# A change to a kernel

A Trainium2 kernel in Tile. Each change is traced through the code before it is run; then its result is given, and at the end why.

## The inputs

From the reference program:

~~~python
kernel_name = 'mk_xattn_seq_d1_seqx_r4_088bf2'
_drawn_inputs = setup_inputs
def setup_inputs(seed: int=0):
    np.random.seed(seed)
    _w = jnp.asarray
    def _rec_inputs():
        import jax
        import jax.numpy as jnp
        _rk = jax.random.key(seed)
        x = -0.000719 + 1.001 * jax.random.normal(jax.random.fold_in(_rk, 1), (8, 112, 320), jnp.float32)
        _lenS = 112 - jax.random.randint(jax.random.fold_in(_rk, 7), (8,), 0, max(1, 112 // 4) + 1, jnp.int32)
        _lenS2 = 375 - jax.random.randint(jax.random.fold_in(_rk, 8), (8,), 0, max(1, 375 // 4) + 1, jnp.int32)
        _ctx_2048P = jax.random.normal(jax.random.fold_in(_rk, 11), (8, 16, 512), jnp.float32)
        _ctx_2048c = jax.random.dirichlet(jax.random.fold_in(_rk, 511), 0.3 * jnp.ones((16,), jnp.float32), (8, 375))
        _ctx_2048t = jnp.einsum('bsk,bkd->bsd', _ctx_2048c, _ctx_2048P)
        _ctx_2048t = _ctx_2048t * jax.lax.rsqrt(jnp.mean(jnp.square(_ctx_2048t)) + 1e-12) * 0.953939
        ctx_2048 = 0.00257118 + 0.99863 * (_ctx_2048t + 0.3 * jax.random.normal(jax.random.fold_in(_rk, 611), (8, 375, 512), jnp.float32))
        fside_S_0 = jax.random.uniform(jax.random.fold_in(_rk, 12), (112,), jnp.float32, 0.0, 0.999706)
        return (x, ctx_2048, fside_S_0)
    x, ctx_2048, fside_S_0 = _rec_inputs()
    def _L0_xattn_setup():
        import jax, jax.numpy as jnp
        import numpy as np
        HEADS = 20
        NUM_TOKENS = 4
        IP_SCALE = 1.0
        SEM_SCALE = 0.5
        RESCALE = 1.0
        EPS = 1e-12
        def _l2norm(x, axis=-1):
            n = jnp.sqrt(jnp.sum(x * x, axis=axis, keepdims=True))
            return x / jnp.maximum(n, EPS)
        key = jax.random.key(seed)
        ks = jax.random.split(key, 10)
        B, S, C = (2, 256, 320)
        T, E = (81, 512)
        inp = {'hidden_states': jax.random.normal(ks[0], (B, S, C), jnp.float32), 'encoder_hidden_states': jax.random.normal(ks[1], (B, T, E), jnp.float32), 'spatial_mask': jax.random.uniform(ks[2], (S,), jnp.float32), 'W_q': jax.random.normal(ks[3], (C, C), jnp.float32) * C ** (-0.5), 'W_k': jax.random.normal(ks[4], (E, C), jnp.float32) * E ** (-0.5), 'W_v': jax.random.normal(ks[5], (E, C), jnp.float32) * E ** (-0.5), 'W_k_ip': jax.random.normal(ks[6], (E, C), jnp.float32) * E ** (-0.5), 'W_v_ip': jax.random.normal(ks[7], (E, C), jnp.float32) * E ** (-0.5), 'W_out': jax.random.normal(ks[8], (C, C), jnp.float32) * C ** (-0.5), 'b_out': jnp.zeros((C,), jnp.float32)}
        return inp
    _L0_xattn_all = _L0_xattn_setup()
    _L0_xattn_in = {k: v for k, v in _L0_xattn_all.items() if k in ('W_q', 'W_k', 'W_v', 'W_k_ip', 'W_v_ip', 'W_out', 'b_out')}
    del _L0_xattn_all
    return {'x': x, 'ctx_2048': ctx_2048, 'fside_S_0': fside_S_0, 'L0_xattn_W_q': _L0_xattn_in['W_q'], 'L0_xattn_W_k': _L0_xattn_in['W_k'], 'L0_xattn_W_v': _L0_xattn_in['W_v'], 'L0_xattn_W_k_ip': _L0_xattn_in['W_k_ip'], 'L0_xattn_W_v_ip': _L0_xattn_in['W_v_ip'], 'L0_xattn_W_out': _L0_xattn_in['W_out'], 'L0_xattn_b_out': _L0_xattn_in['b_out']}
def setup_inputs(seed=0):
    import zlib
    import numpy as np
    out = dict(_drawn_inputs(seed))
    spreads = {'L0_xattn_b_out': (0.0, 0.1)}
    factors = {}
    for name, (base, spread) in spreads.items():
        noise = np.random.default_rng([zlib.crc32(name.encode()), seed]).standard_normal(out[name].shape)
        drawn = base * np.exp(spread * noise) if base else spread * noise
        out[name] = jnp.asarray(drawn.astype(out[name].dtype))
    for name, factor in factors.items():
        out[name] = (out[name] * factor).astype(out[name].dtype)
    return out
~~~

## The kernel

This version passes the check below.

~~~python
from contextlib import ExitStack
import concourse.bass as bass
import concourse.tile as tile
from concourse import mybir
from concourse.masks import make_identity
from concourse._compat import with_exitstack
F32 = mybir.dt.float32
AF = mybir.ActivationFunctionType
ALU = mybir.AluOpType
AX = mybir.AxisListType
HEADS = 20
NIP = 4
SEM_SCALE = 0.5
EPS = 1e-12
@with_exitstack
def kernel_body(
    ctx: ExitStack,
    tc: tile.TileContext,
    x: bass.AP,
    ehs: bass.AP,
    smask: bass.AP,
    w_q: bass.AP,
    w_k: bass.AP,
    w_v: bass.AP,
    w_k_ip: bass.AP,
    w_v_ip: bass.AP,
    w_out: bass.AP,
    b_out: bass.AP,
    out: bass.AP,
):
    nc = tc.nc
    P = 128
    B, S, C = x.shape
    T, E = ehs.shape[1:]
    H = HEADS
    D = C // H
    TT = T - NIP
    NT = (T + P - 1) // P
    TP = NT * P
    NE = E // P
    HC = P // D
    NC = (C + P - 1) // P
    CP = NC * P
    RG = 32
    HN = H * NIP
    VW = NIP + 1 + D
    UW = TT + VW
    UV = UW - D
    SCALE = D ** -0.5
    N = B * NIP
    GROUP = 4
    NG = H // GROUP
    BLK = TP // RG
    QN = P // RG
    WC = [UW - c * P for c in range(NT)]
    OFF = [QN * sum(WC[:c]) for c in range(NT)]
    UCOL = QN * sum(WC)
    GCOL = [sum(UV - k * P for k in range(c)) for c in range(NT + 1)]
    assert (H, D, NC, NT, P) == (20, 16, 3, 3, 128) and RG == 2 * D
    groups = [[i * HC + 2 * a + r for a in range(GROUP)] for i in range(2) for r in range(2)]
    groups.append([2 * HC + a for a in range(GROUP)])
    const = ctx.enter_context(tc.tile_pool(name="const", bufs=1))
    io = ctx.enter_context(tc.tile_pool(name="io", bufs=2))
    work = ctx.enter_context(tc.tile_pool(name="work", bufs=2))
    small = ctx.enter_context(tc.tile_pool(name="small", bufs=3))
    dram = ctx.enter_context(tc.tile_pool(name="dram", bufs=2, space=bass.MemoryType.DRAM))
    ps_qd = ctx.enter_context(tc.tile_pool(name="ps_qd", bufs=4, space=bass.MemoryType.PSUM))
    ps_sc = ctx.enter_context(tc.tile_pool(name="ps_sc", bufs=2, space=bass.MemoryType.PSUM))
    ps_mm = ctx.enter_context(tc.tile_pool(name="ps_mm", bufs=2, space=bass.MemoryType.PSUM))
    def bank(name, spare=False):
        if spare:
            return ps_sc.tile([P, 512], F32, tag="sc", name=name)
        return ps_mm.tile([P, 512], F32, tag="mm", name=name)
    engines = {mybir.EngineType.PE, mybir.EngineType.SP, mybir.EngineType.DVE}
    ctx.enter_context(tc.manual_schedule(engines=engines))
    prologue = ctx.enter_context(ExitStack())
    prologue.enter_context(tc.manual_schedule())
    x_sb = const.tile([S, B, C], F32, tag="x_sb", name="x_sb")
    wq_sb = const.tile([P, NC, CP], F32, tag="wq_sb", name="wq_sb")
    wk_sb = const.tile([P, NE, CP], F32, tag="wk_sb", name="wk_sb")
    wv_sb = const.tile([P, NE, C], F32, tag="wv_sb", name="wv_sb")
    wip = work.tile([P, UCOL], F32, tag="u", name="wip")
    wkip_sb = wip[:, : NE * CP].rearrange("p (e f) -> p e f", f=CP)
    wvip_sb = wip[:, NE * CP : NE * (CP + C)].rearrange("p (e f) -> p e f", f=C)
    wo_sb = const.tile([P, NC, C], F32, tag="wo_sb", name="wo_sb")
    ip_sb = const.tile([N, E], F32, tag="ip_sb", name="ip_sb")
    sm_sb = const.tile([S, 1], F32, tag="sm_sb", name="sm_sb")
    bias_sb = const.tile([S, C], F32, tag="bias_sb", name="bias_sb")
    FULL = C // P
    REST = C - FULL * P
    def load_channels(eng, t, w):
        eng.dma_start(t[:, :FULL, :C], w[: FULL * P, :].rearrange("(i p) f -> p i f", p=P))
        eng.dma_start(t[:REST, FULL, :C], w[FULL * P :, :])
    def load_embed(eng, t, w):
        eng.dma_start(t[:, :, :C], w.rearrange("(e p) f -> p e f", p=P))
    def spread(eng, t):
        v = t[:, :, FULL * P :].rearrange("p k (a r d) -> p k a r d", r=2, d=D)
        for a in (3, 2, 1):
            eng.tensor_copy(v[:, :, a, 0, :], v[:, :, a // 2, a % 2, :])
        eng.memset(v[:, :, :, 1, :], 0.0)
    def load_ctx(b):
        ct = io.tile([P, NT, E], F32, tag="ct", name=f"ct_{b}")
        for c in range(NT):
            rows = min(P, T - c * P)
            some = rows - rows % 16
            nc.sync.dma_start(ct[:some, c, :], ehs[b, c * P : c * P + some, :])
            if some < rows:
                nc.sync.dma_start(ct[some:rows, c, :], ehs[b, c * P + some : c * P + rows, :])
        return ct
    loaded = {0: load_ctx(0)}
    nc.scalar.dma_start(ip_sb, ehs[:, TT:, :])
    nc.scalar.dma_start(x_sb[:, 0, :], x[0])
    load_channels(nc.scalar, wq_sb, w_q)
    load_embed(nc.sync, wk_sb, w_k)
    wv_in = work.tile([P, BLK, P], F32, tag="xgT", name="wv_in")
    wv_in = wv_in.rearrange("p j k -> p (j k)")[:, : NE * C].rearrange("p (e f) -> p e f", f=C)
    load_embed(nc.sync, wv_in, w_v)
    ident = const.tile([P, P], F32, tag="ident", name="ident")
    make_identity(nc, ident)
    nc.gpsimd.memset(wq_sb[REST:, FULL, :], 0.0)
    half = const.tile([P, P], F32, tag="half", name="half")
    nc.gpsimd.memset(half, 1.0)
    for q in range(QN):
        nc.gpsimd.memset(half[q * RG : (q + 1) * RG, q * RG : (q + 1) * RG], 0.5)
    hmask = const.tile([P, HC], F32, tag="hmask", name="hmask")
    nc.vector.tensor_reduce(
        hmask, ident.rearrange("p (h d) -> p h d", d=D), AX.X, ALU.add
    )
    nc.vector.tensor_scalar_mul(hmask, hmask, SCALE)
    emask = const.tile([P, 2], F32, tag="emask", name="emask")
    nc.vector.tensor_reduce(
        emask, hmask.rearrange("p (g r) -> p r g", r=2), AX.X, ALU.add
    )
    ug = const.tile([P, GCOL[NT]], F32, tag="ug", name="ug")
    for c in range(NT):
        nc.gpsimd.memset(ug[:, GCOL[c + 1] - 1 : GCOL[c + 1]], 1.0)
    NX = 2
    x_ring = []
    for i in range(NX):
        xt = const.tile([P, QN, TP], F32, tag=f"xg_{i}", name=f"xg_{i}")
        nc.gpsimd.memset(xt, 0.0)
        x_ring.append(xt)
    attn_ring = []
    for i in range(2):
        attn_ring.append(const.tile([S, CP], F32, tag=f"attn_{i}", name=f"attn_{i}"))
    def more_constants():
        nc.gpsimd.memset(wo_sb[REST:, FULL, :], 0.0)
        for at in attn_ring:
            nc.gpsimd.memset(at[:, C:], 0.0)
    ipT = const.tile([P, NE, N], F32, tag="ipT", name="ipT")
    ipnT = const.tile([P, NE, N], F32, tag="ipnT", name="ipnT")
    kipb = const.tile([P, NC, B, HC, NIP], F32, tag="kipb", name="kipb")
    vipd = dram.tile([N, C], F32, tag="vipd", name="vipd", bufs=1)
    def order_values():
        wv_by = wv_sb.rearrange("p e (a g d) -> p e a g d", g=NG, d=D)
        for i in range(FULL):
            nc.vector.tensor_copy(
                wv_by[:, :, :, 2 * i : 2 * i + 2, :],
                wv_in[:, :, i * P : (i + 1) * P].rearrange("p e (a r d) -> p e a r d", r=2, d=D),
            )
        nc.vector.tensor_copy(
            wv_by[:, :, :, 2 * FULL, :],
            wv_in[:, :, FULL * P :].rearrange("p e (a d) -> p e a d", d=D),
        )
    def normalised_prompts():
        sq = work.tile([N, E], F32, tag="ipn", name="ipsq", bufs=1)
        ss = small.tile([N, 1], F32, tag="ipss", name="ipss", bufs=1)
        nc.vector.tensor_tensor_reduce(
            out=sq, in0=ip_sb, in1=ip_sb, scale=1.0, scalar=0.0, op0=ALU.mult, op1=ALU.add,
            accum_out=ss,
        )
        nc.vector.tensor_scalar_max(ss, ss, EPS * EPS)
        rn = small.tile([N, 1], F32, tag="iprn", name="iprn", bufs=1)
        nc.scalar.activation(rn, ss, AF.Sqrt)
        nc.vector.reciprocal(rn, rn)
        ipn = work.tile([N, E], F32, tag="ipn", name="ipn", bufs=1)
        nc.vector.tensor_scalar(ipn, ip_sb, rn, 0.5, op0=ALU.mult, op1=ALU.mult)
        yield
        for src, dst, n in ((ipn, ipnT, "n"), (ip_sb, ipT, "r")):
            ps = bank(f"ps_ipT{n}")
            for e in range(NE):
                nc.tensor.transpose(
                    ps[:, e * N : (e + 1) * N], src[:, e * P : (e + 1) * P], ident[:N, :N]
                )
            nc.vector.tensor_copy(
                dst, ps[:, : NE * N].rearrange("p (e n) -> p e n", n=N)
            )
        yield
    def prompt_projections():
        for i in range(NC):
            ps = bank(f"ps_kip{i}")
            for e in range(NE):
                nc.tensor.matmul(
                    ps[:, :N],
                    wkip_sb[:, e, i * P : (i + 1) * P],
                    ipT[:, e, :],
                    start=(e == 0),
                    stop=(e == NE - 1),
                )
            kip = work.tile([P, N], F32, tag="kip", name=f"kip_{i}")
            nc.scalar.copy(kip, ps[:, :N])
            nc.vector.tensor_tensor(
                kipb[:, i],
                kip.rearrange("p (b n) -> p b n", n=NIP).unsqueeze(2).to_broadcast([P, B, HC, NIP]),
                hmask.unsqueeze(1).unsqueeze(3).to_broadcast([P, B, HC, NIP]),
                ALU.mult,
            )
            yield
        ps = bank("ps_vip")
        for e in range(NE):
            nc.tensor.matmul(
                ps[:N, :C], ipT[:, e, :], wvip_sb[:, e, :], start=(e == 0), stop=(e == NE - 1)
            )
        vip = work.tile([N, C], F32, tag="vip", name="vip", bufs=1)
        nc.scalar.copy(vip, ps[:N, :C])
        yield
        nc.sync.dma_start(vipd, vip)
        yield
    queries = {}
    pairs = [[0]] + [list(range(b, min(b + 2, B))) for b in range(1, B, 2)]
    def project_queries(bs):
        n = len(bs)
        xT = work.tile([P, NC, 2 * S], F32, tag="xT", name=f"xT_{bs[0]}", bufs=1)
        qT = work.tile([P, NC, 2 * S], F32, tag="qT", name=f"qT_{bs[0]}", bufs=2)
        qm = work.tile([P, NC, 2, 2 * S], F32, tag="qm", name=f"qm_{bs[0]}", bufs=2)
        for j, b in enumerate(bs):
            queries[b] = (qT, qm, j)
        nc.gpsimd.memset(xT[REST:, FULL, :], 0.0)
        for i in range(NC):
            cn = min(P, C - i * P)
            ps = bank(f"ps_x_{bs[0]}_{i}", spare=bs[0] > 1 and i == 0)
            for j, b in enumerate(bs):
                nc.tensor.transpose(
                    ps[:cn, j * S : (j + 1) * S], x_sb[:, b, i * P : i * P + cn], ident[:S, :S]
                )
            nc.scalar.copy(xT[:cn, i, : n * S], ps[:cn, : n * S])
            yield
        for i in range(NC):
            ps = bank(f"ps_q_{bs[0]}_{i}")
            for j in range(NC):
                nc.tensor.matmul(
                    ps[:, : n * S],
                    wq_sb[:, j, i * P : (i + 1) * P],
                    xT[:, j, : n * S],
                    start=(j == 0),
                    stop=(j == NC - 1),
                )
            for r in range(2 if i < FULL else 1):
                nc.vector.tensor_scalar_mul(
                    qm[:, i, r, : n * S], ps[:, : n * S], emask[:, r : r + 1]
                )
            nc.scalar.copy(qT[:, i, : n * S], ps[:, : n * S])
            yield
    st = {}
    def load_next(b):
        if 2 <= b < B:
            loaded[b] = load_ctx(b)
    def begin(b):
        s = st[b] = dict(ct=loaded.pop(b))
        s["ctxT"] = work.tile([P, NE, TP], F32, tag="ctxT", name=f"ctxT_{b}")
        nc.gpsimd.memset(s["ctxT"][:, :, T:], 0.0)
        s["kT"] = work.tile([P, NC, TT], F32, tag="kT", name=f"kT_{b}")
        s["ud"] = dram.tile([P, GCOL[NT]], F32, tag="ud", name=f"ud_{b}")
        s["vext"] = work.tile([P, NT, GROUP, NG, D], F32, tag="vext", name=f"vext_{b}", bufs=1)
        s["vd"] = dram.tile([TP, C], F32, tag="vd", name=f"vd_{b}")
        s["u"] = work.tile([P, UCOL], F32, tag="u", name=f"u_{b}")
        s["vr"] = work.tile([P, BLK, NG, D], F32, tag="vr", name=f"vr_{b}")
        s["ipl"] = work.tile([S, H, NIP], F32, tag="ipl", name=f"ipl_{b}")
        s["ss"] = work.tile([S, H], F32, tag="ss", name=f"ss_{b}")
        s["pvs"] = work.tile([S, H, VW], F32, tag="pvs", name=f"pvs_{b}")
        s["vip"] = work.tile([S, NIP, H, D], F32, tag="vipb", name=f"vip_{b}")
    def region(b, c):
        w = WC[c]
        return st[b]["u"][:, OFF[c] : OFF[c] + QN * w].rearrange("p (q w) -> p q w", w=w)
    def transposed_context(b):
        begin(b)
        s = st[b]
        ct, ctxT = s["ct"], s["ctxT"]
        for c in range(NT):
            rows = min(P, TT - c * P)
            ps = bank(f"ps_c_{b}_{c}", spare=b > 1 and c == 2)
            for e in range(NE):
                nc.tensor.transpose(
                    ps[:, e * P : e * P + rows],
                    ct[:rows, c, e * P : (e + 1) * P],
                    ident[:rows, :rows],
                )
            o = ctxT[:, :, c * P : c * P + rows]
            i = ps.rearrange("p (e t) -> p e t", t=P)[:, :, :rows]
            if c % 2 and b < 2:
                nc.vector.tensor_copy(o, i)
            else:
                nc.scalar.copy(o, i)
            yield
    def gram(b):
        ctxT = st[b]["ctxT"]
        nc.gpsimd.tensor_copy(ctxT[:, :, TT:T], ipnT[:, :, b * NIP : (b + 1) * NIP])
        for c in range(NT):
            t0 = c * P
            k = min(P, TT - t0)
            ps = bank(f"ps_g_{b}_{c}")
            for e in range(NE):
                nc.tensor.matmul(
                    ps[:, : T - t0],
                    ctxT[:, e, t0 : t0 + P],
                    ctxT[:, e, t0:T],
                    start=(e == 0),
                    stop=(e == NE - 1),
                )
            g = ug[:, GCOL[c] : GCOL[c] + T - t0]
            nc.scalar.mul(g, ps[:, : T - t0], 2.0)
            nc.gpsimd.tensor_tensor(g[:, :k], g[:, :k], half[:, :k], ALU.mult)
            yield
    def gram_to_dram(b, c0=0, c1=NT):
        cols = slice(GCOL[c0], GCOL[c1])
        nc.sync.dma_start(st[b]["ud"][:, cols], ug[:, cols])
    def gram_to_groups(b, chunks):
        s = st[b]
        for c in chunks:
            for a in range(GROUP):
                nc.sync.dma_start(
                    region(b, c)[a * RG : (a + 1) * RG, :, : UV - c * P],
                    s["ud"][:, GCOL[c] : GCOL[c + 1]].rearrange("(q i) t -> i q t", i=RG),
                )
    def keys(b):
        s = st[b]
        for i in range(NC):
            ps = bank(f"ps_k_{b}_{i}")
            for e in range(NE):
                nc.tensor.matmul(
                    ps[:, :TT],
                    wk_sb[:, e, i * P : (i + 1) * P],
                    s["ctxT"][:, e, :TT],
                    start=(e == 0),
                    stop=(e == NE - 1),
                )
            nc.scalar.copy(s["kT"][:, i, :], ps[:, :TT])
            yield
    def values(b):
        s = st[b]
        ctxT, vext = s["ctxT"], s["vext"]
        for c in range(NT):
            ps = bank(f"ps_v_{b}_{c}")
            for e in range(NE):
                nc.tensor.matmul(
                    ps[:, :C],
                    ctxT[:, e, c * P : (c + 1) * P],
                    wv_sb[:, e, :],
                    start=(e == 0),
                    stop=(e == NE - 1),
                )
            nc.scalar.copy(vext[:, c].rearrange("p a g d -> p (a g d)"), ps[:, :C])
            yield
    def values_to_dram(b, eng):
        eng.dma_start(
            st[b]["vd"].rearrange("(c p) x -> p c x", p=P),
            st[b]["vext"].rearrange("p c a g d -> p c (a g d)"),
        )
    def values_to_groups(b, eng):
        s = st[b]
        w = NG * D
        for a in range(GROUP):
            eng.dma_start(
                s["vr"][a * RG : (a + 1) * RG].rearrange("p j g d -> p j (g d)"),
                s["vd"][:, a * w : (a + 1) * w].rearrange("(j i) x -> i j x", i=RG),
            )
    def prompt_values(b):
        nc.sync.dma_start(
            st[b]["vip"].rearrange("p n h d -> p (n h d)"),
            vipd[b * NIP : (b + 1) * NIP, :].rearrange("n c -> (n c)").partition_broadcast(S),
        )
    def placed(b, g):
        s = st[b]
        for c in range(NT):
            nc.gpsimd.tensor_copy(
                region(b, c)[:, :, UV - c * P :], s["vr"][:, c * QN : (c + 1) * QN, g, :]
            )
    def prompt_logits(b):
        s = st[b]
        qT, _, j = queries[b]
        ps = bank(f"ps_ip_{b}")
        for i in range(NC):
            heads = slice(0, HC, 1) if i < FULL else slice(0, HC, 2)
            hn = min(HC, H - i * HC)
            nc.tensor.matmul(
                ps[:S, i * HC * NIP : (i * HC + hn) * NIP],
                qT[:, i, j * S : (j + 1) * S],
                kipb[:, i, b, heads, :],
                start=True,
                stop=True,
            )
        nc.scalar.copy(s["ipl"], ps[:S, :HN].rearrange("p (h n) -> p h n", n=NIP))
        yield
    def scores(b, g, a):
        s = st[b]
        _, qm, j = queries[b]
        i, r = g // 2, g % 2
        ps = ps_sc.tile([P, 512], F32, tag="sc", name=f"ps_s_{b}_{g}_{a}")
        nc.tensor.matmul(
            ps[:S, :TT],
            qm[a * RG : (a + 1) * RG, i, r, j * S : (j + 1) * S],
            s["kT"][a * RG : (a + 1) * RG, i, :],
            start=True,
            stop=True,
        )
        s["sc", g, a] = ps
    def probabilities(b, g, a):
        s = st[b]
        ps = s.pop(("sc", g, a))
        nmx = small.tile([S, 1], F32, tag="nmx", name=f"nmx_{b}_{g}_{a}", bufs=4)
        nc.vector.tensor_reduce(nmx, ps[:S, :TT], AX.X, ALU.max, negate=True)
        if a == 0:
            s["p", g] = work.tile([S, GROUP, TT], F32, tag="p", name=f"p_{b}_{g}", bufs=3)
        p = s["p", g][:, a, :]
        nc.scalar.activation(p, ps[:S, :TT], AF.Exp, bias=nmx)
        xg = x_ring[(b * NG + g) % NX]
        nc.sync.dma_start(
            xg[a * RG : a * RG + S // QN, :, :TT], p
        )
    def transposed(b, g):
        xg = x_ring[(b * NG + g) % NX]
        xT = work.tile([P, BLK, P], F32, tag="xgT", name=f"xgT_{b}_{g}")
        nc.vector.transpose(
            xT.rearrange("p j (k q) -> p q j k", q=QN),
            xg.rearrange("p q (j k) -> p q j k", k=RG),
        )
        st[b]["xT", g] = xT
    def multiplied(b, g):
        s = st[b]
        xT = s.pop(("xT", g))
        banks = []
        for a in range(GROUP):
            if b == B - 1 and (g * GROUP + a) % 6 >= 4:
                banks.append(bank(f"ps_qd_{b}_{g}_{a}"))
            else:
                banks.append(ps_qd.tile([P, 512], F32, tag="qd", name=f"ps_qd_{b}_{g}_{a}"))
        for j in range(BLK):
            c, q = j // QN, j % QN
            for a in range(GROUP):
                nc.tensor.matmul(
                    banks[a][:S, j * RG : UW],
                    xT[a * RG : (a + 1) * RG, j, :S],
                    region(b, c)[a * RG : (a + 1) * RG, q, q * RG :],
                    start=(j == 0),
                    stop=(j == BLK - 1),
                )
            yield
        s["qd", g] = banks
    def reduced(b, g):
        s = st[b]
        for a, (h, ps) in enumerate(zip(groups[g], s.pop(("qd", g)))):
            nc.scalar.copy(s["pvs"][:, h, :], ps[:S, TT:UW])
            junk = small.tile([S, TT], F32, tag="junk", name=f"junk_{b}_{h}", bufs=1)
            nc.vector.tensor_tensor_reduce(
                out=junk,
                in0=ps[:S, :TT],
                in1=s["p", g][:, a, :],
                scale=1.0,
                scalar=0.0,
                op0=ALU.mult,
                op1=ALU.add,
                accum_out=s["ss"][:, h : h + 1],
            )
        del s["p", g]
    def finish(b, heads=(0, H), eng=None, late=False):
        s = st[b]
        eng = eng or nc.gpsimd
        h0, h1 = heads
        n = h1 - h0
        part = slice(h0, h1)
        def sm(name):
            return small.tile([S, H], F32, tag=name, name=f"{name}_{b}_{h0}", bufs=2)[:, :n]
        def sm4(name):
            return small.tile([S, H, NIP], F32, tag=name, name=f"{name}_{b}_{h0}", bufs=2)[:, :n]
        def over_ip(t):
            return t.unsqueeze(2).to_broadcast([S, n, NIP])
        pvs = s["pvs"][:, part]
        if not late:
            s["xb"] = work.tile([S, C], F32, tag="xb", name=f"xb_{b}", bufs=1)
            nc.gpsimd.tensor_tensor(s["xb"], x_sb[:, b, :], bias_sb, ALU.add)
        z = sm("z")
        nc.vector.tensor_copy(z, pvs[:, :, NIP])
        z2 = sm("z2")
        nc.vector.scalar_tensor_tensor(z2, z, EPS * EPS, z, ALU.mult, ALU.mult)
        rn = sm("rn")
        nc.vector.tensor_tensor(rn, s["ss"][:, part], z2, ALU.max)
        nc.scalar.activation(rn, rn, AF.Sqrt)
        nc.vector.reciprocal(rn, rn)
        zr = sm("zr")
        nc.vector.reciprocal(zr, z)
        attn = attn_ring[b % 2]
        ah = attn[:, :C].rearrange("p (h d) -> p h d", d=D)[:, part]
        eng.tensor_tensor(
            ah, pvs[:, :, NIP + 1 :], zr.unsqueeze(2).to_broadcast([S, n, D]), ALU.mult
        )
        fu = sm4("fu")
        nc.vector.tensor_tensor(fu, pvs[:, :, :NIP], over_ip(rn), ALU.mult)
        nc.vector.scalar_tensor_tensor(fu, fu, SEM_SCALE, s["ipl"][:, part], ALU.mult, ALU.add)
        mx = sm("mx")
        nc.vector.tensor_reduce(mx, fu, AX.X, ALU.max)
        nc.vector.tensor_tensor(fu, fu, over_ip(mx), ALU.subtract)
        ex = sm4("ex")
        nc.scalar.activation(ex, fu, AF.Exp)
        yield
        sx = sm("sx")
        nc.vector.tensor_reduce(sx, ex, AX.X, ALU.add)
        rx = sm("rx")
        nc.vector.reciprocal(rx, sx)
        nc.vector.tensor_scalar_mul(rx, rx, sm_sb)
        w = sm4("w")
        nc.vector.tensor_tensor(w, ex, over_ip(rx), ALU.mult)
        wv = work.tile([S, NIP, H, D], F32, tag="wv", name=f"wv_{b}_{h0}", bufs=1)[:, :, :n]
        eng.tensor_tensor(
            wv,
            s["vip"][:, :, part],
            w.rearrange("p h n -> p n h").unsqueeze(3).to_broadcast([S, NIP, n, D]),
            ALU.mult,
        )
        eng.tensor_tensor(wv[:, :2], wv[:, :2], wv[:, 2:], ALU.add)
        eng.tensor_tensor(ah, ah, wv[:, 0], ALU.add)
        eng.tensor_tensor(ah, ah, wv[:, 1], ALU.add)
        yield
        i0, i1 = h0 * D // P, -(-h1 * D // P)
        ps = bank(f"ps_a_{b}_{h0}")
        for i in range(i0, i1):
            nc.tensor.transpose(
                ps[:, i * S : (i + 1) * S], attn[:, i * P : (i + 1) * P], ident[:S, :S]
            )
        aT = work.tile([P, NC, S], F32, tag="aT", name=f"aT_{b}_{h0}")
        nc.scalar.copy(
            aT[:, i0:i1], ps[:, i0 * S : i1 * S].rearrange("p (i s) -> p i s", s=S)
        )
        yield
        if not late:
            s["o"] = bank(f"ps_o_{b}", spare=b < B - 1)
        ps = s["o"]
        for i in range(i0, i1):
            nc.tensor.matmul(
                ps[:S, :C], aT[:, i, :], wo_sb[:, i, :], start=(i == 0), stop=(i == NC - 1)
            )
        if h1 < H:
            yield
            return
        ob = work.tile([S, C], F32, tag="ob", name=f"ob_{b}", bufs=1)
        nc.vector.tensor_tensor(ob, ps[:S, :C], s["xb"], ALU.add)
        yield
        nc.sync.dma_start(out[b], ob)
        del st[b]
        yield
    def drain(*gens):
        for gen in gens:
            for _ in gen:
                pass
    LEAD = 2
    steps = [(b, g) for b in range(B) for g in range(NG)]
    gens = {}
    def run(key, make, pieces=1):
        if key not in gens:
            gens[key] = make()
        for _ in range(pieces):
            next(gens[key], None)
    def between(b, g):
        nb = b + 1
        new = nb < B
        later = [bs for bs in pairs if bs[0] == (nb if b == 0 else nb + 1)]
        if g == 0:
            if b == 0:
                run(("pp",), None)
            if new:
                run(("g", nb), lambda: gram(nb), 3)
            if b > 0:
                run(("f", b - 1), lambda: finish(b - 1))
        if g == 1:
            if new:
                run(("v", nb), lambda: values(nb), 2)
            run(("t", b), lambda: prompt_logits(b))
            if b > 0:
                run(("f", b - 1), None)
        if g == 2 and new:
            run(("v", nb), None)
            run(("k", nb), lambda: keys(nb))
        if g == 3:
            if new:
                run(("k", nb), None, 2)
            if b > 0:
                run(("f", b - 1), None)
        if g == 4:
            if nb + 1 < B:
                run(("c", nb + 1), lambda: transposed_context(nb + 1), 3)
            if b > 0:
                run(("f", b - 1), None)
        if b == 0 and g in (1, 2) or b > 0 and g == 4:
            for bs in later:
                run(("q", bs[0]), lambda: project_queries(bs), 3 if b == 0 else 6)
    prompts = normalised_prompts()
    context = transposed_context(0)
    products = gram(0)
    next(prompts)
    next(context)
    next(context)
    next(prompts)
    next(context)
    order_values()
    for c in range(NT):
        next(products)
        gram_to_dram(0, c, c + 1)
    load_embed(nc.sync, wkip_sb, w_k_ip)
    loaded[1] = load_ctx(1)
    spread(nc.gpsimd, wq_sb)
    spread(nc.gpsimd, wk_sb)
    drain(project_queries(pairs[0]))
    run(("k", 0), lambda: keys(0))
    gram_to_groups(0, range(NT))
    for a in (0, 1):
        scores(0, 0, a)
        probabilities(0, 0, a)
    run(("v", 0), lambda: values(0))
    for a in (2, 3):
        scores(0, 0, a)
        probabilities(0, 0, a)
    run(("v", 0), None, 2)
    values_to_dram(0, nc.scalar)
    for a in (0, 1):
        scores(0, 1, a)
        probabilities(0, 1, a)
    run(("k", 0), None)
    for a in (2, 3):
        scores(0, 1, a)
        probabilities(0, 1, a)
    values_to_groups(0, nc.scalar)
    transposed(0, 0)
    run(("k", 0), None)
    spread(nc.gpsimd, wkip_sb)
    load_embed(nc.sync, wvip_sb, w_v_ip)
    nc.sync.dma_start(x_sb[:, 1:5, :], x[1:5].rearrange("b s c -> s b c"))
    load_channels(nc.sync, wo_sb, w_out)
    nc.sync.dma_start(sm_sb, smask.unsqueeze(1))
    nc.sync.dma_start(bias_sb, b_out.partition_broadcast(S))
    nc.sync.dma_start(x_sb[:, 5:, :], x[5:].rearrange("b s c -> s b c"))
    drain(transposed_context(1))
    run(("pp",), prompt_projections, 3)
    placed(0, 0)
    more_constants()
    prologue.close()
    for n, (b, g) in enumerate(steps):
        coming = steps[n + LEAD] if n + LEAD < len(steps) else None
        for j, _ in enumerate(multiplied(b, g)):
            at = {0: (0, 1), 4: (2, 3)}.get(j, ())
            for a in at if coming else ():
                scores(*coming, a)
                probabilities(*coming, a)
            if j == 2 and n + 1 < len(steps):
                transposed(*steps[n + 1])
        reduced(b, g)
        if n + 1 < len(steps):
            placed(*steps[n + 1])
        new = b + 1 < B
        if g == 0 and b > 1:
            run(("f", b - 2), None)
        if new:
            if g == 1:
                gram_to_dram(b + 1)
                load_next(b + 2)
            elif g == 2:
                gram_to_groups(b + 1, (0, 1))
            elif g == 3:
                gram_to_groups(b + 1, (2,))
                values_to_dram(b + 1, nc.sync)
        if g == 1 and b == 0:
            run(("pp",), None)
        if g == 2:
            prompt_values(b)
        between(b, g)
        if g == 3 and new:
            values_to_groups(b + 1, nc.sync)
        if g == 3 and not new:
            first = finish(b, (0, FULL * HC))
            next(first)
            next(first)
    run(("f", B - 2), None)
    drain(first)
    drain(finish(B - 1, (FULL * HC, H), nc.vector, late=True))
_INS = [
    "x",
    "ctx_2048",
    "fside_S_0",
    "L0_xattn_W_q",
    "L0_xattn_W_k",
    "L0_xattn_W_v",
    "L0_xattn_W_k_ip",
    "L0_xattn_W_v_ip",
    "L0_xattn_W_out",
    "L0_xattn_b_out",
]
_OUTS = [((8, 112, 320), "float32")]
def kernel(**inputs):
    import numpy as _np
    import concourse.bacc as _bacc
    import concourse.tile as _tile
    from concourse import mybir as _mybir
    from concourse.bass_utils import run_bass_kernel_spmd as _run
    nc = _bacc.Bacc("TRN2", target_bir_lowering=False, num_devices=1)
    arrays, args = {}, []
    for name in _INS:
        a = _np.ascontiguousarray(inputs[name])
        arrays[f"in_{name}_dram"] = a
        args.append(
            nc.dram_tensor(
                f"in_{name}_dram", a.shape, _mybir.dt.from_np(a.dtype), kind="ExternalInput"
            ).ap()
        )
    for i, (shape, dtype) in enumerate(_OUTS):
        dt = _mybir.dt.from_np(_np.dtype(dtype))
        args.append(nc.dram_tensor(f"out_{i}_dram", shape, dt, kind="ExternalOutput").ap())
    with _tile.TileContext(nc) as tc:
        kernel_body(tc, *args)
    r = _run(nc, [arrays], core_ids=[0])
    got = tuple(r.results[0][f"out_{i}_dram"] for i in range(len(_OUTS)))
    return got[0]
~~~

## The check

Each version is built for the chip and then run in the instruction-level simulator with its race detector on. The run must end, and the outputs must be finite and agree with the reference within bounds. A version can fail by a data race, a semaphore race, a deadlock, NaN or inf, wrong values, a read of memory that it has not written, or a refusal by the build. The simulator fills memory that was never written with NaN and refuses most reads of bytes that still belong to an earlier tile. Tile gives a tile its slot at its first write; tiles of one tag take their slots in the order in which the code first writes them, while other ready work may be reordered; a deadlock over slots is found when the kernel is built.

## Change 1, to the kernel above

~~~diff
--- before.py
+++ after.py
@@ -420,10 +420,15 @@
     def transposed(b, g):
         xg = x_ring[(b * NG + g) % NX]
         xT = work.tile([P, BLK, P], F32, tag="xgT", name=f"xgT_{b}_{g}")
-        nc.vector.transpose(
-            xT.rearrange("p j (k q) -> p q j k", q=QN),
-            xg.rearrange("p q (j k) -> p q j k", k=RG),
-        )
+        rows = xT.rearrange("p j (k q) -> p q j k", q=QN)
+        blocks = xg.rearrange("p q (j k) -> p q j k", k=RG)
+        if b == B - 1 and g > 0:
+            xq = work.tile([P, NE, TP], F32, tag="ctxT", name=f"xq_{b}_{g}")
+            xq = xq.rearrange("p e t -> p (e t)").rearrange("p (q j k) -> p q j k", q=QN, k=RG)
+            nc.vector.transpose(xq, blocks)
+            nc.scalar.copy(rows, xq)
+        else:
+            nc.vector.transpose(rows, blocks)
         st[b]["xT", g] = xT
     def multiplied(b, g):
         s = st[b]
@@ -462,7 +467,7 @@
                 accum_out=s["ss"][:, h : h + 1],
             )
         del s["p", g]
-    def finish(b, heads=(0, H), eng=None, late=False):
+    def finish(b, heads=(0, H), eng=None):
         s = st[b]
         eng = eng or nc.gpsimd
         h0, h1 = heads
@@ -474,25 +479,24 @@
             return small.tile([S, H, NIP], F32, tag=name, name=f"{name}_{b}_{h0}", bufs=2)[:, :n]
         def over_ip(t):
             return t.unsqueeze(2).to_broadcast([S, n, NIP])
+        def over_d(t):
+            return t.unsqueeze(2).to_broadcast([S, n, D])
         pvs = s["pvs"][:, part]
-        if not late:
+        z = pvs[:, :, NIP]
+        if h0 == 0:
             s["xb"] = work.tile([S, C], F32, tag="xb", name=f"xb_{b}", bufs=1)
             nc.gpsimd.tensor_tensor(s["xb"], x_sb[:, b, :], bias_sb, ALU.add)
-        z = sm("z")
-        nc.vector.tensor_copy(z, pvs[:, :, NIP])
         z2 = sm("z2")
         nc.vector.scalar_tensor_tensor(z2, z, EPS * EPS, z, ALU.mult, ALU.mult)
+        zr = sm("zr")
+        nc.vector.reciprocal(zr, z)
+        attn = attn_ring[b % 2]
+        ah = attn[:, :C].rearrange("p (h d) -> p h d", d=D)[:, part]
+        eng.tensor_tensor(ah, pvs[:, :, NIP + 1 :], over_d(zr), ALU.mult)
         rn = sm("rn")
         nc.vector.tensor_tensor(rn, s["ss"][:, part], z2, ALU.max)
         nc.scalar.activation(rn, rn, AF.Sqrt)
         nc.vector.reciprocal(rn, rn)
-        zr = sm("zr")
-        nc.vector.reciprocal(zr, z)
-        attn = attn_ring[b % 2]
-        ah = attn[:, :C].rearrange("p (h d) -> p h d", d=D)[:, part]
-        eng.tensor_tensor(
-            ah, pvs[:, :, NIP + 1 :], zr.unsqueeze(2).to_broadcast([S, n, D]), ALU.mult
-        )
         fu = sm4("fu")
         nc.vector.tensor_tensor(fu, pvs[:, :, :NIP], over_ip(rn), ALU.mult)
         nc.vector.scalar_tensor_tensor(fu, fu, SEM_SCALE, s["ipl"][:, part], ALU.mult, ALU.add)
@@ -506,9 +510,8 @@
         nc.vector.tensor_reduce(sx, ex, AX.X, ALU.add)
         rx = sm("rx")
         nc.vector.reciprocal(rx, sx)
-        nc.vector.tensor_scalar_mul(rx, rx, sm_sb)
         w = sm4("w")
-        nc.vector.tensor_tensor(w, ex, over_ip(rx), ALU.mult)
+        nc.vector.scalar_tensor_tensor(w, ex, sm_sb, over_ip(rx), ALU.mult, ALU.mult)
         wv = work.tile([S, NIP, H, D], F32, tag="wv", name=f"wv_{b}_{h0}", bufs=1)[:, :, :n]
         eng.tensor_tensor(
             wv,
@@ -531,7 +534,7 @@
             aT[:, i0:i1], ps[:, i0 * S : i1 * S].rearrange("p (i s) -> p i s", s=S)
         )
         yield
-        if not late:
+        if h0 == 0:
             s["o"] = bank(f"ps_o_{b}", spare=b < B - 1)
         ps = s["o"]
         for i in range(i0, i1):
@@ -576,6 +579,8 @@
             run(("t", b), lambda: prompt_logits(b))
             if b > 0:
                 run(("f", b - 1), None)
+        if g == 2 and not new:
+            run(("f", b - 1), None)
         if g == 2 and new:
             run(("v", nb), None)
             run(("k", nb), lambda: keys(nb))
@@ -587,7 +592,7 @@
         if g == 4:
             if nb + 1 < B:
                 run(("c", nb + 1), lambda: transposed_context(nb + 1), 3)
-            if b > 0:
+            if b > 0 and new:
                 run(("f", b - 1), None)
         if b == 0 and g in (1, 2) or b > 0 and g == 4:
             for bs in later:
@@ -642,7 +647,11 @@
     placed(0, 0)
     more_constants()
     prologue.close()
+    parts = [finish(B - 1, (i * HC, (i + 1) * HC)) for i in range(FULL)]
+    tail = ctx.enter_context(ExitStack())
     for n, (b, g) in enumerate(steps):
+        if n == len(steps) - 1:
+            tail.enter_context(tc.manual_schedule())
         coming = steps[n + LEAD] if n + LEAD < len(steps) else None
         for j, _ in enumerate(multiplied(b, g)):
             at = {0: (0, 1), 4: (2, 3)}.get(j, ())
@@ -668,18 +677,19 @@
                 values_to_dram(b + 1, nc.sync)
         if g == 1 and b == 0:
             run(("pp",), None)
-        if g == 2:
+        if g == (2 if new else 1):
             prompt_values(b)
         between(b, g)
+        if not new and g in (2, 3):
+            next(parts[g - 2])
+            next(parts[g - 2])
         if g == 3 and new:
             values_to_groups(b + 1, nc.sync)
-        if g == 3 and not new:
-            first = finish(b, (0, FULL * HC))
-            next(first)
-            next(first)
     run(("f", B - 2), None)
-    drain(first)
-    drain(finish(B - 1, (FULL * HC, H), nc.vector, late=True))
+    drain(parts[0])
+    last = finish(B - 1, (FULL * HC, H), nc.vector)
+    next(last)
+    drain(parts[1], last)
 _INS = [
     "x",
     "ctx_2048",
~~~

### Trace

1. The diff, hunk by hunk.
 - `transposed`: for b=7 and g=1..4, the DVE transpose goes into `xq` (tag "ctxT", 2 slots), then `nc.scalar.copy(rows, xq)` fills xgT.
 - `finish`: `late` goes, and `h0 == 0` decides `xb` and `s["o"]`. Tag "z" goes and z becomes a view of `pvs`. The zr and ah lines move up, and `w` becomes one `scalar_tensor_tensor` with `sm_sb`.
 - `between`: at b=7, piece 3 of finish(6) comes at g=2, and g=4 has none.
 - Main loop: `parts` holds finish(7) for heads 0-8 and 8-16. A `tail` manual schedule starts at step 39, and `prompt_values(7)` comes at g=1.
 - End: parts[0], then the first piece of `last` (heads 16-20), then parts[1] and the rest of `last`.

2. Does `xq` map elements as the old direct transpose did? `xq` is [128, 4, 384], 1536 elements per partition. The regrouping `(q j k)` with q=4, k=32 gives j=12, also 1536, which equals BLK=12. The old call wrote output index [p,q,j,k] into `rows`; the new one writes the same index into dense `xq`, and the copy moves [p,q,j,k] to [p,q,j,k]. `rows` has steps 1, 128 and 4 for q, j and k: three free dims, as the transpose output had. Both operands are SBUF fp32 starting at partition 0, and ScalarE may read and write SBUF. Every byte of `xq` is written before the copy, and every byte of xgT by the copy.

3. Are the "ctxT" slots free? The last batch tiles are ctxT_6 and ctxT_7. ctxT_7 is read by gram at (6,0), values at (6,1) and (6,2), and keys through (6,3). ctxT_8 never exists, because `nb + 1 < B` fails for nb=7. `transposed(7,1)` is emitted inside multiplied(7,0), so xq_7_1 takes the slot of ctxT_6 and xq_7_2 that of ctxT_7, with all readers earlier. xq_7_3 waits for the ACT copy of xq_7_1, emitted two groups before. The tile has the same shape as ctxT, so space does not grow, and "z" frees some.

4. Can the xgT slots wedge now that ACT makes the first write? xgT_7_1 needs the slot of xgT_6_4, whose matmuls end with step (6,4). xgT_7_2, emitted in multiplied(7,1), needs xgT_7_0, used by multiplied(7,0). xgT_7_4, emitted in multiplied(7,3), needs xgT_7_2. Each wait points backwards in PE order. All four copies come before the tail. PE reads xT from the same tile, so Tile gives it the wait on ACT.

5. Are the heads ready for each part? `groups[0]` is 0,2,4,6; `groups[1]` is 1,3,5,7; `groups[2]` and `groups[3]` cover 8..15; `groups[4]` covers 16..19. parts[0] starts after reduced(7,2), so heads 0..7 are complete. parts[1] starts after reduced(7,3), so 8..15 are complete. `last` starts after reduced(7,4). `ipl` for b=7 is written by `prompt_logits` at between(7,1), before parts[0]. `prompt_values(7)` is issued at (7,1) and read in piece 2 of parts[0] at (7,2). Its slot belonged to vip_5, last read by piece 2 of finish(5) at (6,1). finish(6) reads vip_6, loaded at (6,2).

6. Do the pieces of finish(6) still all run? Five yields: g=0 piece 1, g=1 piece 2, g=2 piece 3 (new line), g=3 piece 4 (`ob_6`), and after the loop `run(("f", B - 2), None)` gives piece 5, the store. g=4 is skipped by `b > 0 and new`, so the count is five.

7. Suspicion: tag "xb" has one slot, and parts[0] writes xb_7 at (7,2) while xb_6 is read by `ob_6` only at between(7,3). Does GpSimd's wait close a cycle? `ob_6` needs ps_o_6, hence aT_6 and PE through multiplied(7,3). That needs `placed(7,3)` on GpSimd, which is emitted before `between(7,2)` and so before xb_7. DVE work ahead of `ob_6` is parts[0] pieces 1-2, transposed(7,4) and reduced(7,3). None reads xb, nor a GpSimd result issued after it: in parts[0] DVE produces z2, zr, rn, fu, mx, sx, rx and w, and only GpSimd consumes zr and w. So there is no cycle even with GpSimd in code order. The tail starts at (7,4), after `ob_6`.

8. Other single-slot tags. "wv": finish(6) uses it at (7,1), parts[0] at (7,2), parts[1] at (7,3). `last` writes its own in piece 2, after `drain(parts[1], last)` has exhausted parts[1]. "ob": ob_6 is stored after the loop and ob_7 is written later. Two-slot small tags (rn, fu, ex, w, rx): parts[1] finished pieces 1-2 at (7,3), before `next(last)`, so no older reader lies ahead.

9. PSUM. At (7,2) the indices 10 and 11 modulo 6 give 4 and 5, so a=2,3 take both "mm" banks, freed by reduced(7,2) before ps_a_6. At (7,3) no index gives 4 or 5. At (7,4), 16 and 17 give 4 and 5, so a=0,1 take "mm" until reduced(7,4). Then come ps_a_7_0, ps_o_7, ps_a_7_8 in the slot of ps_a_7_0 after its ACT copy, and ps_a_7_16 after that. ps_o_7 holds one bank and the transposes use the other. ps_o_6 is an "sc" tile at (7,3), when scores(7,4) have all been issued during multiplied(7,2).

10. The output accumulation: i ranges are 0-1, 1-2 and 2-3. `start` is true only at i=0 in parts[0], `stop` only at i=2 in `last`. The Trainium skill's PSUM page says `first_mm` clears the whole bank over the written quadrants; the intervening transposes are in another bank, so the partial sum survives. `s["o"]` is set by `drain(parts[0])` before parts[1] reads it, and `del st[7]` runs only in `last`, after parts[1].

11. Arithmetic. `w = (ex*sm_sb)*rx` is the old product in another order. `sm_sb` is [112,1] and all inputs start at partition 0, so VectorE's start-quadrant hazard on the Trainium skill's page does not arise. The view z feeds `z2` and `reciprocal` with the same values as its copy did. ah moves before rn and depends only on pvs and zr. `attn_ring[1]` was last read for b=5 at (6,3), and its columns 320..383 were zeroed by `more_constants`.

12. The tail: `tail` is entered on `ctx` last, so it leaves first, nested as `prologue` was. Inside it every slot wait in steps 8 and 9 points to earlier code, so code order on ACT and GpSimd adds no cycle.

13. Weighing: the riskiest access is xb_7 written ahead of the `ob_6` read, closed by `placed(7,3)` preceding it and by no DVE or PE work before `ob_6` needing it. Next is xgT filled through `xq`, closed by identical indexing and free ctxT slots. The forecast is a pass.

Verdict before the run: it passes the check (chance of passing: 88 in 100).

### Result

The version passed the check. It also gave the right result on a Trainium2 chip.

## Why change 1 passed

A near version read memory that it had not written, or went out of bounds:

~~~text
RuntimeError: Attempt to read data for sbuf tensor vip_7_4264 (id: 502) accessed memory that's potentially conflicting with
  - vip_5_2968 (line 271, id: 353)
~~~

From that version to this one:

~~~diff
--- before.py
+++ after.py
@@ -580,4 +580,6 @@
             if b > 0:
                 run(("f", b - 1), None)
+        if g == 2 and not new:
+            run(("f", b - 1), None)
         if g == 2 and new:
             run(("v", nb), None)
@@ -591,5 +593,5 @@
             if nb + 1 < B:
                 run(("c", nb + 1), lambda: transposed_context(nb + 1), 3)
-            if b > 0:
+            if b > 0 and new:
                 run(("f", b - 1), None)
         if b == 0 and g in (1, 2) or b > 0 and g == 4:
@@ -674,12 +676,12 @@
                 gram_to_groups(b + 1, (2,))
                 values_to_dram(b + 1, nc.sync)
+        if g == 1 and b == 0:
+            run(("pp",), None)
+        if g == (2 if new else 1):
+            prompt_values(b)
+        between(b, g)
         if not new and g in (2, 3):
             next(parts[g - 2])
             next(parts[g - 2])
-        if g == 1 and b == 0:
-            run(("pp",), None)
-        if g == 2:
-            prompt_values(b)
-        between(b, g)
         if g == 3 and new:
             values_to_groups(b + 1, nc.sync)
~~~

The weak point is the order between loading `vip_7` and its first reader. `parts[0]` runs two pieces at step (7,2), and the second multiplies `s["vip"][:, :, part]` into `wv`. The only writer of that tile is the DMA in `prompt_values(b)`.

Here `if g == (2 if new else 1):` issues that DMA at (7,1) for the last batch, and at (7,2) the `next(parts[g - 2])` lines stand after both `prompt_values` and `between`. The write therefore precedes the read in code order, and Tile orders the pair. The slot is free: tag "vipb" has two slots, so `vip_7` follows `vip_5`, last read in piece 2 of `finish(5)` at (6,1).

The near version had `if g == 2: prompt_values(b)` below the two `next` calls. At (7,2) it read `vip_7` before any write, while the bytes still belonged to `vip_5`. The message names exactly these two tiles; the reader is the `wv` multiply, the only one that the code has. The deciding rules are stated under "The check": a slot comes at first write, and the simulator refuses most reads of bytes that still belong to an earlier tile.

The moved pieces of `finish(6)` also put `ob_6` at (7,3); the message says nothing about those lines.

The trace in hindsight. The forecast was right. Step 5 decided it: the load is "issued at (7,1) and read in piece 2 of parts[0] at (7,2)", with the slot taken from `vip_5`. That is the pair in the near version's message, though the last step ranked `xb_7` as the riskiest access instead. The pass settles, for this build and simulator run, the doubts over the "xb" slot in step 7, the `xq` slots in step 3, the `xgT` slots in step 4 and the banks in step 9. The separate chip run gave the right result. No step rested on left-out lines.

To carry over. When part of a generator is pulled earlier in a software-pipelined loop, list each tile it reads and check that the DMA filling that tile is issued earlier in code order, on the special last trip too.
